# A change to a kernel

A Trainium2 kernel in raw Bass. Each change is traced through the code before it is run; then its result is given, and at the end why.

## The inputs

The reference program's inputs, by name, type and shape:

~~~text
x: float32 [2, 1024, 256]
ctx_1024: float32 [2, 77, 256]
mask_BxS2_if1: int32 [2, 77]
L0_attn_qW: float32 [4, 64, 64]
L0_attn_qb: float32 [4, 64]
L0_attn_kW: float32 [4, 64, 64]
L0_attn_kb: float32 [4, 64]
L0_attn_vW: float32 [4, 64, 64]
L0_attn_vb: float32 [4, 64]
L0_attn_oW: float32 [4, 64, 64]
L0_attn_ob: float32 [4, 64]
L0_attn_J: float32 [256]
L0_xattn_W0: float32 [256, 256]
L0_xattn_W1: float32 [256, 256]
L0_ffn_w1: float32 [8, 256, 1024]
L0_ffn_b1: float32 [8, 1024]
L0_ffn_w2: float32 [8, 1024, 256]
L0_ffn_b2: float32 [8, 256]
L1_attn_A_param: float32 [256]
L1_attn_B_vec: float32 [256]
L1_attn_C_vec: float32 [256]
L1_attn_D_vec: float32 [256]
L1_attn_W_proj: float32 [256, 256]
L1_attn_b_proj: float32 [256]
L1_attn_gamma: float32 [256]
L1_attn_beta: float32 [256]
L1_xattn_Wq: float32 [256, 256]
L1_xattn_bq: float32 [256]
L1_xattn_Wk: float32 [256, 256]
L1_xattn_bk: float32 [256]
L1_xattn_Wv: float32 [256, 256]
L1_xattn_bv: float32 [256]
L1_xattn_Wo: float32 [256, 256]
L1_xattn_bo: float32 [256]
L1_ffn_w_gate: float32 [768, 256]
L1_ffn_w_up: float32 [768, 256]
L1_ffn_w_down: float32 [256, 768]
~~~

## The kernel

This version passes the check below. Parts that the changes do not touch are left out, as marked.

~~~python
from contextlib import ExitStack
import concourse.bass as bass
import numpy as np
from concourse import mybir
F32 = mybir.dt.float32
F16 = mybir.dt.float16
BF16 = mybir.dt.bfloat16
I16 = mybir.dt.int16
U16 = mybir.dt.uint16
I32 = mybir.dt.int32
ACT = mybir.ActivationFunctionType
ALU = mybir.AluOpType
AX = mybir.AxisListType
MAXABS = bass.bass_isa.ReduceOp.absmax
P = 128
B, L, D = 2, 1024, 256
T = B * L // P
TB = T // B
KD = D // P
H, DH = 16, 16
NP = H // 2
UN = B * NP
NQ = 4
DQ = D // NQ
LC = 77
E, FF = 8, 1024
FT = FF // P
TE = T // E
# ... lines 29 to 43 left out
LN_A, LN_B, LN_C, LN_E, LN_F = 0, 8, 8 + G4, 8 + 3 * G4 + E, 9 + 4 * G4 + E
# ... lines 45 to 52 left out
HT = 13
# ... lines 54 to 79 left out
def decoder(nc, a, out):
    w_kept = nc.dram_tensor("w_kept", (P, 18, D), F32, kind="Internal").ap()
    with ExitStack() as ctx:
        sems = {}
        def sem(name):
            if name not in sems:
                sems[name] = ctx.enter_context(nc.semaphore(name))
            return sems[name]
        WORDS = 53200
        arena = ctx.enter_context(nc.sbuf_tensor("arena", [P, WORDS], F32))
        PS = ctx.enter_context(nc.psum_tensor("banks", [P, 8, 512], F32))
# ... lines 91 to 108 left out
        ident = keep(P)
# ... lines 110 to 126 left out
        vraw = keep(P)
        vecT = keep(E * FT + 6 * KD)
        b1T = vecT[:, 0:E * FT].rearrange("p (e k) -> p e k", e=E)
        convA, convB, convC, convD, bqT, bkT = (vecT[:, E * FT + KD * i:E * FT + KD * i + KD] for i in range(6))
# ... lines 131 to 146 left out
        Wmem = l0x(2, KD, D)
        WoRaw = Wmem[:, 0]
        vtmp = Wmem[:, 1]
        ctxv = l0x(B, D)
        ctxT = l0x(KD, B * LC)
        CWT = l0x(KD, 2, B * LC)
        Gm = l0x(B, LC)
        keepm = l0x(B * LC)
        maskb = l0x(B, LC, dt=BF16)
# ... lines 156 to 163 left out
        for _ in range(4):
            W1r.append(ring(KD, FF))
            W2r.append(ring(FT, D))
# ... lines 167 to 190 left out
        rden = [a5(NP, 4) for _ in range(2)]
# ... lines 192 to 196 left out
        hT = [mid(FT, TE * P) for _ in range(2)]
        b2b = mid(E, D)
# ... lines 199 to 204 left out
        ctxR = zz(B, KD, HEAD2 + LC + HEAD2)
        zz(B * KD * HC * LC - B * KD * (P + HEAD2))
# ... lines 207 to 209 left out
        Kbd = zz(KD, B, HC, LC)
        Vx = zz(B, KD, 2, P)
        zz(B * KD * 3 * P)
# ... lines 213 to 216 left out
        kTx = zz(B * LC)
        cb = at(28672, 28672 + 4 * LC * G4 + B * KD * HC * LC)
# ... lines 219 to 258 left out
        def bank(n, dt=F32):
            v = PS[:, n, :]
            return v if dt == F32 else v.bitcast(dt)
# ... lines 262 to 264 left out
        def _(sp):
# ... lines 266 to 269 left out
            for g in range(G4):
                sp.dma_start(X[:, 4 * g:4 * g + 4, :], xf[:, 4 * g:4 * g + 4, :]).then_inc(sem(f"x_in{g}"), 16)
                if g == 0:
                    for m, b in enumerate(("qb", "kb", "vb", "ob")):
                        sp.dma_start(braw[:, m].rearrange("p w o -> p (w o)"),
                                     row(a["L0_attn_" + b].rearrange("w o -> (w o)")).to_broadcast([P, D])).then_inc(sem("quat_b_in"), 16)
            sp.wait_ge(sem("ctx_zeroed"), 1)
            for b in range(B):
                sp.dma_start(ctxv[0:LC, b, :], a["ctx_1024"][b]).then_inc(sem("mem_in"), 16)
            sp.dma_start(vraw[0:E * FT], a["L0_ffn_b1"].rearrange("e (k p) -> (e k) p", p=P)).then_inc(sem("vec_in"), 16)
            for i, w in enumerate(("attn_A_param", "attn_B_vec", "attn_C_vec", "attn_D_vec", "xattn_bq", "xattn_bk")):
                sp.dma_start(vraw[E * FT + KD * i:E * FT + KD * i + KD], a["L1_" + w].rearrange("(k p) -> k p", p=P)).then_inc(sem("vec_in"), 16)
            for i in range(2):
                sp.dma_start(Wmem[:, i], a[f"L0_xattn_W{i}"].rearrange("(k p) d -> p k d", p=P)).then_inc(sem("mem_in"), 16)
            sp.dma_start(keepm.bitcast(I32), a["mask_BxS2_if1"].rearrange("b l -> (b l)").rearrange("(a n) -> a n", a=1)
                         .to_broadcast([P, B * LC])).then_inc(sem("mem_in"), 16)
# ... lines 286 to 319 left out
            for i, w in enumerate(("L1_attn_b_proj", "L1_attn_gamma", "L1_attn_beta", "L1_xattn_bo")):
                sp.dma_start(bc1[:, i], row(a[w]).to_broadcast([P, D])).then_inc(sem("l1_w_in"), 16)
            sp.dma_start(bvb, row(a["L1_xattn_bv"]).to_broadcast([P, D])).then_inc(sem("l1_w_in"), 16)
            sp.dma_start(b2b.rearrange("p e d -> p (e d)"), row(a["L0_ffn_b2"].rearrange("e d -> (e d)")).to_broadcast([P, E * D])).then_inc(sem("ffn_b_in"), 16)
            sp.wait_ge(sem("mem_cw"), KD)
# ... lines 325 to 342 left out
        def _(pool):
            pool.memset(ident, 0.0).then_inc(sem("const"), 1)
            pool.memset(ctxv.rearrange("p b d -> p (b d)"), 0.0).then_inc(sem("ctx_zeroed"), 1)
            pool.wait_ge(sem("const"), 1)
            pool.affine_select(out=ident, in_=ident, compare_op=ALU.not_equal, fill=1.0, base=0,
                               pattern=[[-1, P]], channel_multiplier=1).then_inc(sem("const"), 1)
            pool.wait_ge(sem("const"), 2)
            pool.tensor_copy(ident16, ident).then_inc(sem("const"), 1)
# ... lines 351 to 355 left out
            pool.memset(Gm.rearrange("p b l -> p (b l)"), 0.0).then_inc(sem("const"), 1)
            for w in range(2):
                pool.memset(VS[w].rearrange("p t h w -> p (t h w)"), 0.0).then_inc(sem("const"), 1)
            def ln_power(step, n, at=0):
                pool.wait_ge(sem("ln_stat"), step + 1)
                pool.tensor_scalar(veps[:, at:at + n], mv[:, at:at + n, 1], LN_EPS, None, ALU.add).then_inc(sem("ln_eps"), 1)
                pool.wait_ge(sem("ln_eps"), step + 1)
                pool.tensor_tensor(rstd[:, at:at + n], veps[:, at:at + n], expo[:, at:at + n], ALU.pow).then_inc(sem("ln_rstd"), 1)
            def low_part(t):
                pool.wait_ge(sem("qn"), t + 1)
                pool.wait_ge(sem("qk_hi"), t + 1)
                u0 = NP * (t // TB)
                src = qn[t % 2].rearrange("p m c d -> p m (c d)").rearrange("p m (u w) -> p m u w", u=NP)
                for m in range(2):
                    hi, lo = (QKH[:, m, u0:u0 + NP, t % TB, part, :] for part in range(2))
# ... lines 371 to 398 left out
            def late_low(t):
                pool.wait_ge(sem("qn"), t + 1)
                u0 = NP * (t // TB)
                src = qn[t % 2].rearrange("p m c d -> p m (c d)").rearrange("p m (u w) -> p m u w", u=NP)
                for m in range(2):
                    hi, lo = (QKH[:, m, u0:u0 + NP, t % TB, part, :] for part in range(2))
                    ins = pool.tensor_tensor(lo, src[:, m], hi, ALU.subtract)
                ins.then_inc(sem("qk_lo"), 1)
            def x_plus_bias(g):
                pool.wait_ge(sem("x_tr"), 4 * g + 4)
                pool.tensor_tensor(X[:, 4 * g:4 * g + 4, :], X[:, 4 * g:4 * g + 4, :],
                                   bq4[:, 3:4, :].to_broadcast([P, 4, D]), ALU.add).then_inc(sem("x_plus_bo"), 1)
# ... lines 411 to 434 left out
            def rows_kept(part, s, base, step, sign):
                for q in range(2):
                    v = vmask[:, part, 4 * q + s:4 * q + s + 1]
                    ins = pool.affine_select(out=v, in_=v, compare_op=ALU.is_ge, fill=0.0, base=base + step * q, pattern=[[1, 1]],
# ... lines 439 to 451 left out
            def x_plus_b2(e):
                pool.wait_ge(sem("xg_tr"), FFN_X + e // 2 + 1)
                pool.tensor_tensor(X[:, 2 * e:2 * e + 2, :], X[:, 2 * e:2 * e + 2, :],
                                   b2b[:, e:e + 1, :].to_broadcast([P, 2, D]), ALU.add).then_inc(sem("x_plus_b2"), 1)
# ... lines 456 to 459 left out
            def x_plus_bproj(g):
                pool.wait_ge(sem("ln_c"), 2 * g + 2)
                pool.tensor_tensor(XB3[g], X[:, 4 * g:4 * g + 4, :], bc1[:, 0:1, :].to_broadcast([P, 4, D]), ALU.add).then_inc(sem("x3_plus"), 1)
            def x_plus_beta(g):
                pool.tensor_tensor(XG[g], X[:, 4 * g:4 * g + 4, :], bc1[:, 2:3, :].to_broadcast([P, 4, D]), ALU.add).then_inc(sem("x3_plus"), 1)
            def x_plus_bo(g):
                pool.wait_ge(sem("xg_tr"), XA_N[g] + 1)
                pool.tensor_tensor(X[:, 4 * g:4 * g + 4, :], X[:, 4 * g:4 * g + 4, :],
                                   bc1[:, 3:4, :].to_broadcast([P, 4, D]), ALU.add).then_inc(sem("x_plus_box"), 1)
            def weights(n):
                pool.wait_ge(sem("xa_rs"), n + 1)
                pool.tensor_tensor(Ex[n % 4], Ex[n % 4], rdx[:, n % 4, :, None].to_broadcast([P, HC, LC]), ALU.mult).then_inc(sem("xa_w"), 1)
            for e in range(E - 2):
# ... lines 473 to 475 left out
                if e == 1:
                    for n in range(4, E):
# ... lines 478 to 489 left out
            ln_power(LN_CN[E - 2], 2, 4)
            pool.wait_ge(sem("ln_c"), E - 1)
# ... lines 492 to 495 left out
            for n in range(UX):
                if n + 2 < UX:
                    weights(n + 2)
                if n == 0:
                    ln_power(LN_CN[E - 1], 2, 4)
# ... lines 501 to 504 left out
                for step in XA_LN.get(n, ()):
                    ln_power(step, 4)
# ... lines 507 to 520 left out
        def _(act):
            act.dma_start(Jb, row(a["L0_attn_J"]).to_broadcast([P, D])).then_inc(sem("j_in"), 16)
# ... lines 523 to 536 left out
            def v_evac(t):
                act.wait_ge(sem("v_mm"), t + 1)
                act.activation(VV[:, NP * (t // TB):NP * (t // TB) + NP, t % TB, :],
                               bank(3 + 2 * (t % 2))[:, 0:D].rearrange("p (u w) -> p u w", u=NP), ACT.Copy).then_inc(sem("v_evac"), 1)
# ... lines 541 to 551 left out
            def high(t):
                act.wait_ge(sem("qn"), t + 1)
                u0 = NP * (t // TB)
                act.activation(QKH[:, :, u0:u0 + NP, t % TB, 0, :],
                               qn[t % 2].rearrange("p m c d -> p m (c d)").rearrange("p m (u w) -> p m u w", u=NP), ACT.Copy).then_inc(sem("qk_hi"), 1)
            act.wait_ge(sem("const"), 9)
            x_evac(0)
            for t in range(HT):
# ... lines 560 to 567 left out
                v_evac(t)
# ... lines 569 to 586 left out
            act.wait_ge(sem("mem_ctxT"), 1)
            act.wait_ge(sem("pv_done"), TB * UN)
            for b in range(B):
                rows = ctxT[:, :, LC * b:LC * b + LC]
# ... lines 591 to 604 left out
            def mem_exp(hop, s):
                t0, t1 = MEM_SETS[s]
                act.wait_ge(sem("mem_d"), MEM_AT[hop, s] + 1)
                for t in range(t0, t1):
                    at = 2 * LC * (t - t0) + LC * hop
# ... lines 610 to 643 left out
            act.wait_ge(sem("vec_T"), 1)
            act.activation(sc[:, 20:22], convA, ACT.Sigmoid).then_inc(sem("conv_a"), 1)
            xT_evac(FFN_X, 0)
            act.sem_inc(sem("ffn_h_free"), FT)
            def expert_gelu(e, slot, y_count):
                for f in range(FT):
# ... lines 650 to 793 left out
        def _(dve):
# ... lines 795 to 819 left out
            def mask():
                dve.wait_ge(sem("mem_in"), 16 * 5)
                link(dve.tensor_scalar(maskb.rearrange("p b l -> p (b l)"), keepm.bitcast(I32), 0.0, MASKED, ALU.is_equal, ALU.mult))
                dve.tensor_scalar(keepm, maskb.rearrange("p b l -> p (b l)"), 0.0, -1.0, ALU.is_equal, ALU.mult).then_inc(sem("mem_mask"), 1)
# ... lines 824 to 830 left out
            def normed(t):
# ... lines 832 to 836 left out
                dve.tensor_tensor(qn[t % 2], qk_sb[t], nrm[t % 2][:, :, None, :].to_broadcast([P, 2, NQ, DQ]), ALU.mult).then_inc(sem("qn"), 1)
            def low_part(t):
                dve.wait_ge(sem("qn"), t + 1)
                u0 = NP * (t // TB)
                src = qn[t % 2].rearrange("p m c d -> p m (c d)").rearrange("p m (u w) -> p m u w", u=NP)
                hi, lo = (QKH[:, :, u0:u0 + NP, t % TB, part, :] for part in range(2))
                link(dve.tensor_copy(hi, src))
                dve.tensor_tensor(lo, src, hi, ALU.subtract).then_inc(sem("qk_lo"), 1)
            def stage_queries(u):
                w = u % 2
                if u == NP:
# ... lines 848 to 862 left out
            def stage_values(u):
                w = u % 2
                if u == NP:
                    dve.wait_ge(sem("v_evac"), T)
                if u == 0:
                    dve.wait_ge(sem("j_exp"), 1)
                    dve.wait_ge(sem("const"), 9)
                    dve.wait_ge(sem("v_evac"), TB)
                    dve.tensor_scalar(bq4[:, 2], bq4[:, 2], ec, None, ALU.mult)
                    for v in range(2):
                        ins = dve.tensor_scalar(VS[v][:, :, :, DH:DH + 1], ones[:, 0:1, None, None].to_broadcast([P, TB, 2, 1]), ec, None, ALU.mult)
# ... lines 874 to 876 left out
                for h in range(2):
                    bias = bq4[:, 2, 2 * DH * (u % NP) + DH * h:2 * DH * (u % NP) + DH * h + DH]
                    ins = dve.scalar_tensor_tensor(VS[w][:, :, h, 0:DH], VV[:, u, :, DH * h:DH * h + DH], ec,
                                                   bias[:, None, :].to_broadcast([P, TB, DH]), ALU.mult, ALU.add)
                ins.then_inc(sem("vs"), 1)
            def quantised(n, part):
                s6 = slice(6 * n, 6 * n + 6)
                w = wq[:, s6].rearrange("p k (j i) -> p (k j) i", i=BLK)
                wi = wint[:, s6].rearrange("p k (j i) -> p (k j) i", i=BLK)
                s, r = (v[:, s6].rearrange("p k j -> p (k j)") for v in (wsc, wrc))
                if part == 0:
                    dve.wait_ge(sem(("w_gate_raw", "w_up_raw", "w_down_raw")[n]), 16)
                    link(dve.tensor_reduce(s, w, AX.X, ALU.max, apply_absolute_value=True))
                    link(dve.tensor_scalar(s, s, float(np.float32(1) / np.float32(7)), 1e-12, ALU.mult, ALU.max))
                elif part == 1:
                    link(dve.reciprocal(r, s))
                    link(dve.tensor_tensor(wi, w, r[:, :, None].to_broadcast([P, 48, BLK]), ALU.mult))
                else:
                    dve.tensor_tensor(w, wi, s[:, :, None].to_broadcast([P, 48, BLK]), ALU.mult).then_inc(sem("w_deq"), 1)
            def late_x(t):
                dve.wait_ge(sem("x_tr"), t + 1)
                dve.tensor_copy(xTs[t % 2], bank(7)[:, 0:D].rearrange("p (k n) -> p k n", k=KD)).then_inc(sem("xT"), 1)
            def late_biased(t):
                dve.wait_ge(sem("qk_mm"), t + 1)
                dve.tensor_tensor(qk_sb[t].rearrange("p m c d -> p (m c d)"), bank(7), bq4[:, 0:2].rearrange("p m d -> p (m d)"),
                                  ALU.add).then_inc(sem("qk_biased"), 1)
            def late_qn(t):
                y, v = nrm[t % 2].rearrange("p m d -> p (m d)"), n2[t % 2].rearrange("p m d -> p (m d)")
                w = sq[t % 2][:, 0:2 * DQ]
                dve.wait_ge(sem("n2"), t + 1)
                dve.wait_ge(sem("qk_lo"), t - 1)
                link(dve.tensor_scalar(v, v, 1.0 / QK_UP ** 2, QUAT_EPS / QK_UP ** 2, ALU.mult, ALU.add))
                link(dve.tensor_scalar(y.bitcast(I32), v.bitcast(I32), -0.5, float(RSQRT_SEED), ALU.mult, ALU.add))
                for _ in range(3):
                    link(dve.scalar_tensor_tensor(w, y, -0.5, y, ALU.mult, ALU.mult))
                    link(dve.tensor_tensor(w, w, v, ALU.mult))
                    link(dve.scalar_tensor_tensor(y, w, 1.5, y, ALU.add, ALU.mult))
                link(dve.tensor_tensor(qn[t % 2], qk_sb[t], nrm[t % 2][:, :, None, :].to_broadcast([P, 2, NQ, DQ]), ALU.mult))
                u0 = NP * (t // TB)
                dve.tensor_copy(QKH[:, :, u0:u0 + NP, t % TB, 0, :],
                                qn[t % 2].rearrange("p m c d -> p m (c d)").rearrange("p m (u w) -> p m u w", u=NP)).then_inc(sem("qn"), 1)
            def late_v(t):
                dve.wait_ge(sem("v_mm"), t + 1)
                dve.tensor_copy(VV[:, NP * (t // TB):NP * (t // TB) + NP, t % TB, :],
                                bank(7)[:, 0:D].rearrange("p (u w) -> p u w", u=NP)).then_inc(sem("v_evac"), 1)
            def stats(tiles, at=0):
                view, n = tiles
                for j in range(n):
                    ins = dve.bn_stats(bstat[:, at + j, :], view(j))
                link(ins)
                for j in range(n):
                    ins = dve.bn_aggr(mv[:, at + j, :], bstat[:, at + j, :])
                return ins
            def normalise(src, dst, n, at=0):
                for j in range(n):
                    ins = dve.tensor_scalar(dst(j), src(j), mv[:, at + j, 0:1], rstd[:, at + j:at + j + 1], ALU.subtract, ALU.mult)
                return ins
            def pair(q):
                t = TB * (q // 4) + q % 4
                return lambda j: X[:, t + 4 * j, :]
            def first_heads(q, part):
                dve.wait_ge(sem("o_tr"), 2 * q + part + 1)
                if part == 0 and q >= 2:
                    dve.wait_ge(sem("at_tr"), q - 1)
                o = bank(7).rearrange("p (u j w) -> p u j w", u=4, j=4)
                link(dve.reciprocal(rden0, o[:, :, :, DH]))
                for half in range(2):
                    ins = dve.tensor_tensor(ATT0[q % 2][:, half, P * part:P * part + P].rearrange("p (u h d) -> p u h d", u=4, h=2),
                                            o[:, :, half::2, 0:DH], rden0[:, :, half::2, None].to_broadcast([P, 4, 2, DH]), ALU.mult)
                link(ins)
                dve.sem_inc(sem("att"), 1)
            def first_turned(q):
                dve.wait_ge(sem("at_tr"), q + 1)
                dve.tensor_copy(OT0.rearrange("p h k n -> p (h k n)"), bank(7)).then_inc(sem("oT"), 1)
            def out_residual(r, b):
                t = TB * (r // 4) + r % 4
                dve.wait_ge(sem("wo_mm"), r + 1)
                dve.wait_ge(sem("x_plus_bo"), G4 if r >= 4 else 2)
                xv = X[:, t:t + 5:4, :]
                link(dve.tensor_tensor(xv, bank(b).rearrange("p (h d) -> p h d", h=2), xv, ALU.add))
                stats((pair(r), 2), 2 * (r % 2)).then_inc(sem("ln_stat"), 1)
# ... lines 958 to 963 stand in the diff
                    stage_keys(u + 1)
                    stage_values(u + 1)
                if 1 <= u <= 9:
                    quantised((u - 1) // 3, (u - 1) % 3)
                late = HT + u // 2
                if late < T and u % 2 == 0:
                    late_x(late)
                if late < T and u % 2 == 1:
                    late_biased(late)
                if u < HT - TB:
                    late_qn(TB + u)
                if u in (HT - TB, HT - TB + 1):
# ... lines 976 to 981 stand in the diff
                        if q >= 1:
                            out_norm(q - 1)
                        first_heads(q, 0)
                        first_heads(q, 1)
                    else:
                        first_turned(q)
                        out_residual(q, 7)
                dve.wait_ge(sem("pv_done"), TB * u + TB)
                dve.tensor_copy(OSB[:, u], bank(6)).then_inc(sem("o_evac"), 1)
                if u == HT - TB:
# ... lines 992 to 1012 stand in the diff
                    normed(TB - 1)
                if t == TB + 1:
                    low_part(TB - 1)
                    stage_queries(0)
                if t == TB + 2:
                    stage_keys(0)
                if t == TB + 3:
                    stage_values(0)
            for u in range(UN):
                attn_unit(u)
            for q in range(4, 8 + 3):
                if q < 8:
                    dve.wait_ge(sem("o_tr"), q + 5)
                    if q >= 6:
                        dve.wait_ge(sem("at_tr"), q - 1)
                    o = PS[:, 2 * (q % 2):2 * (q % 2) + 2, :].rearrange("p a b -> p (a b)").rearrange("p (u j w) -> p u j w", u=NP, j=4)
                    link(dve.reciprocal(rden[q % 2], o[:, :, :, DH]))
                    for half in range(2):
                        ins = dve.tensor_tensor(ATT[q % 2][:, half].rearrange("p (u h d) -> p u h d", u=NP, h=2),
                                                o[:, :, half::2, 0:DH], rden[q % 2][:, :, half::2, None].to_broadcast([P, NP, 2, DH]), ALU.mult)
                    ins.then_inc(sem("att"), 1)
                if q == 5:
                    out_norm(3)
                if 6 <= q < 8 + 2:
                    out_residual(q - 2, 6 + q % 2)
                if q >= 7:
                    out_norm(q - 3)
            def mem_lowest(hop, s):
                t0, t1 = MEM_SETS[s]
                dve.wait_ge(sem("mem_h" if hop else "mem_s"), s + 1)
                dve.tensor_reduce(memS[:, 0, t0:t1],
                                  bank(2 + s)[:, 0:2 * LC * (t1 - t0)].rearrange("p (j i l) -> p j i l", i=2, l=LC)[:, :, hop, :],
                                  AX.X, ALU.min).then_inc(sem("mem_d"), 1)
            def mem_weights(hop, s):
                t0, t1 = MEM_SETS[s]
                dve.wait_ge(sem("mem_e"), MEM_AT[hop, s] + 1)
                link(dve.reciprocal(memS[:, 2, t0:t1], memS[:, 1, t0:t1]))
                dve.tensor_tensor(memE[:, t0:t1, :], memE[:, t0:t1, :], memS[:, 2, t0:t1, None].to_broadcast([P, t1 - t0, LC]),
                                  ALU.mult).then_inc(sem("mem_w"), 1)
            def mem_summed(s):
                t0, t1 = MEM_SETS[s]
                dve.wait_ge(sem("mem_wtr"), MEM_AT[1, s] + 1)
                w = memT[0:LC, P * t0:P * t1]
                dve.tensor_tensor(w, bank(1)[0:LC, 0:P * (t1 - t0)], w, ALU.add).then_inc(sem("mem_wsum"), 1)
            def mem_residual(g):
                dve.wait_ge(sem("mem_o"), g + 1)
                xv = X[:, 4 * g:4 * g + 4, :]
                b0 = MEM_OUT[g][0]
                dve.scalar_tensor_tensor(xv.rearrange("p t d -> p (t d)"), xv.rearrange("p t d -> p (t d)"), 2.0,
                                         PS[:, b0:b0 + 2, :].rearrange("p a b -> p (a b)"), ALU.mult, ALU.add).then_inc(sem("mem_y"), 1)
            def mem_stats(g):
                dve.wait_ge(sem("mem_y"), g + 1)
                stats((lambda j: X[:, 4 * g + j, :], 4), 4 * (g % 2)).then_inc(sem("ln_stat"), 1)
            def mem_norm(g):
                dve.wait_ge(sem("ln_rstd"), LN_B + g + 1)
                view = lambda j: X[:, 4 * g + j, :]
                normalise(view, view, 4, 4 * (g % 2)).then_inc(sem("ln_b"), 1)
            mem_lowest(0, 0)
            mem_lowest(0, 1)
            mem_weights(0, 0)
            mem_lowest(0, 2)
            mem_weights(0, 1)
            mem_lowest(0, 3)
            mem_weights(0, 2)
            mem_lowest(1, 0)
            mem_weights(0, 3)
            mem_lowest(0, 4)
            mem_weights(1, 0)
            mem_lowest(1, 1)
            mem_weights(0, 4)
            mem_lowest(0, 5)
            mem_weights(1, 1)
            mem_summed(0)
            mem_weights(0, 5)
            mem_lowest(1, 2)
            mem_summed(1)
            mem_lowest(1, 3)
            mem_weights(1, 2)
            mem_weights(1, 3)
# ... lines 1092 to 1113 left out
            for c in range(KD):
                dve.wait_ge(sem("l1_k_mm"), 1)
                link(dve.tensor_scalar(kTx, bank(6)[:, D * c:D * c + B * LC], bkT[:, c:c + 1], -DH ** -0.5, ALU.add, ALU.mult))
                for h in range(HC):
                    ins = dve.tensor_scalar(Kbd[:, c, :, h, :], kTx.rearrange("p (b l) -> p b l", b=B), hmask[:, h:h + 1], None, ALU.mult)
                link(ins)
            dve.sem_inc(sem("l1_kv"), 1)
            def value_rows(i):
                dve.wait_ge(sem("l1_v_mm"), i + 1)
                v = vtmp.rearrange("p k d -> p (k d)").rearrange("p (b k h d) -> p b k h d", b=B, k=KD, h=HC)
                link(dve.tensor_tensor(vtmp, bank(V_BANK[i]).rearrange("p (b d) -> p b d", b=B), bvb[:, None, :].to_broadcast([P, B, D]), ALU.add))
                for b in range(B):
                    for k in range(KD):
                        ins = dve.tensor_tensor(Vx[:, b, k, i].rearrange("p (h d) -> p h d", h=HC), v[:, b, k],
                                                vmask[:, i, :, None].to_broadcast([P, HC, DH]), ALU.mult)
                link(ins)
                dve.sem_inc(sem("l1_kv"), 1)
            def powers():
                dve.wait_ge(sem("conv_a"), 1)
                for k in range(KD):
                    dve.memset(Apow[:, k, 0:1], 1.0)
                    ins = dve.tensor_tensor_scan(Apow[:, k, 1:L], sc[:, 20 + k:21 + k].to_broadcast([P, L - 1]),
                                                 ones.to_broadcast([P, L - 1]), 1.0, ALU.mult, ALU.mult)
# ... lines 1137 to 1141 left out
            def convolved(g, k, part):
# ... lines 1143 to 1145 left out
                if part == 0:
# ... lines 1147 to 1150 left out
                    link(dve.tensor_tensor_scan(r, ones.to_broadcast([P, 4 * P]), conv_z, carry[:, k:k + 1] if g % 2 else 0.0, ALU.mult, ALU.add))
# ... lines 1152 to 1198 left out
            def x_norm(step, g):
                dve.wait_ge(sem("ln_rstd"), step + 1)
# ... lines 1201 to 1207 left out
            for e in range(1, E - 2):
# ... lines 1209 to 1224 left out
            expert_stats(E - 2, 4)
            expert_norm(E - 2, 4)
# ... lines 1227 to 1273 left out
            expert_stats(E - 1, 4)
            lowest(4)
            expert_norm(E - 1, 4)
# ... lines 1277 to 1390 left out
                stats((lambda j: X[:, t + j, :], n), FINAL_AT[i]).then_inc(sem("ln_stat"), 1)
            def final_norm(i):
                t, n = FINAL[i]
                view = lambda j: X[:, t + j, :]
                dve.wait_ge(sem("ln_rstd"), LN_F + i + 1)
                normalise(view, view, n, FINAL_AT[i]).then_inc(sem("ln_f"), 1)
            for i in range(len(FINAL)):
                t = FINAL[i][0]
                final_sum(i)
                for q in range(t + 8, min(t + 12, T)) if t % 4 == 0 else ():
                    f_round(q)
                if t < T - 2:
                    final_norm(i)
            final_norm(len(FINAL) - 2)
            final_norm(len(FINAL) - 1)
        @block.tensor
        def _(pe):
            pe.wait_ge(sem("const"), 9)
            def x_turn(t):
                pe.wait_ge(sem(f"x_in{t // 4}"), 16)
                if t >= 2:
                    pe.wait_ge(sem("xT"), t - 1)
                for k in range(KD):
                    mm = pe.transpose(bank(t % 2)[:, P * k:P * k + P], X[:, t, P * k:P * k + P], ident)
                mm.then_inc(sem("x_tr"), 1)
            def project(t):
                pe.wait_ge(sem("xT"), t + 1)
                if t >= 2:
                    pe.wait_ge(sem("qk_biased"), t - 1)
                    pe.wait_ge(sem("v_evac"), t - 1)
                pb = 2 + 2 * (t % 2)
                for k in range(KD):
                    mm = pe.matmul(bank(pb), xTs[t % 2][:, k], Wq4[:, k, 0:2, :].rearrange("p m d -> p (m d)"), start=(k == 0), stop=(k == KD - 1))
                mm.then_inc(sem("qk_mm"), 1)
                for k in range(KD):
                    mm = pe.matmul(bank(pb + 1)[:, 0:D], xTs[t % 2][:, k], Wq4[:, k, 2, :], start=(k == 0), stop=(k == KD - 1))
                mm.then_inc(sem("v_mm"), 1)
            def scores(n):
                u, kt, half = n // (2 * TB), n // 2 % TB, n % 2
                if n % (2 * TB) == 0:
                    pe.wait_ge(sem("q_turned"), 16 * u + 16)
                    pe.wait_ge(sem("k_turned"), 16 * u + 16)
                if n >= 3:
                    pe.wait_ge(sem("exp_done"), n - 2)
                for h in range(2):
                    mm = pe.matmul(bank(2 * (n % 3) + h), KT[u % 2][64 * h:64 * h + 64, P * kt:P * kt + P],
                                   QT[u % 2][64 * h:64 * h + 64, 512 * half:512 * half + 512], start=True, stop=True)
                mm.then_inc(sem("qk_done"), 1)
            def values(u, kt):
                w = u % 2
                pe.wait_ge(sem("exp_done"), 2 * (TB * u + kt) + 2)
                if kt == 0:
                    pe.wait_ge(sem("vs"), u + 1)
                    if u >= 1:
                        pe.wait_ge(sem("o_evac"), u)
                for h in range(2):
                    for half in range(2):
                        j = 2 * h + half
                        mm = pe.matmul(PS[32 * j:32 * j + 32, 6, :], VS[w][:, kt, h, :], PT[kt % 2][:, half, h, :],
                                       start=(kt == 0), stop=(kt == TB - 1))
                mm.then_inc(sem("pv_done"), 1)
            def late_turn(t):
                pe.wait_ge(sem("v_evac"), t)
                for k in range(KD):
                    mm = pe.transpose(bank(7)[:, P * k:P * k + P], X[:, t, P * k:P * k + P], ident)
                mm.then_inc(sem("x_tr"), 1)
            def late_project(t, k, m):
                x = xTs[t % 2]
                if m == 0 and k == 0:
                    pe.wait_ge(sem("xT"), t + 1)
                if m == 2 and k == 0:
                    pe.wait_ge(sem("qk_biased"), t + 1)
                c = D * (m % 2)
                mm = pe.matmul(bank(7)[:, c:c + D], x[:, k], Wq4[:, k, m, :], start=(k == 0), stop=(k == KD - 1))
                if k == KD - 1 and m >= 1:
                    mm.then_inc(sem(("qk_mm", "v_mm")[m - 1]), 1)
            def first_turn(q, part):
                if part:
                    pe.wait_ge(sem("att"), 2 * q + 1)
# ... lines 1470 to 1476 stand in the diff
                mm.then_inc(sem("o_tr"), 1)
            def first_att_turn(q):
                pe.wait_ge(sem("att"), 2 * q + 2)
                for n in range(4):
                    mm = pe.transpose(bank(7)[:, P * n:P * n + P], ATT0[q % 2][:, n // 2, P * (n % 2):P * (n % 2) + P], ident)
                mm.then_inc(sem("at_tr"), 1)
            def first_proj(q, half, k):
                if half == 0 and k == 0:
                    pe.wait_ge(sem("oT"), q + 1)
                mm = pe.matmul(bank(7)[:, D * half:D * half + D], OT0[:, half, k], Wq4[:, k, 3, :], start=(k == 0), stop=(k == KD - 1))
                if half == 1 and k == KD - 1:
                    mm.then_inc(sem("wo_mm"), 1)
            def first_out(q, step):
                if step in (0, 5):
                    first_turn(q, step // 5)
                if step == 9:
# ... lines 1493 to 1498 stand in the diff
                        if n < 2 * TB * UN:
                            scores(n)
                    late, step = HT + u // 2, TB * (u % 2) + kt
                    if late < T and step == 0:
                        late_turn(late)
# ... lines 1504 to 1509 stand in the diff
            pe.wait_ge(sem("quat_w"), 1)
            pe.wait_ge(sem("quat_w_upper"), 1)
            for t in range(HT):
# ... lines 1513 to 1543 stand in the diff
                scores(n)
            for u in range(UN):
                attn_unit(u)
            def out_turn(q):
                b, i = q // 4, q % 4
                if q == 4:
                    pe.wait_ge(sem("o_evac"), UN)
                if q >= 6:
                    pe.wait_ge(sem("att"), q + 3)
                for n in range(NP):
                    mm = pe.transpose(PS[:, 2 * (q % 2) + n // 4, P * (n % 4):P * (n % 4) + P], OSB[:, NP * b + n, P * i:P * i + P], ident)
                mm.then_inc(sem("o_tr"), 1)
            def att_turn(q):
                pe.wait_ge(sem("att"), q + 5)
                if q >= 6:
                    pe.wait_ge(sem("oT"), q - 1)
                for n in range(4):
                    mm = pe.transpose(bank(4 + q % 2)[:, P * n:P * n + P], ATT[q % 2][:, n // 2, P * (n % 2):P * (n % 2) + P], ident)
                mm.then_inc(sem("at_tr"), 1)
            def out_proj(q):
                pe.wait_ge(sem("oT"), q + 1)
                if q == 5:
                    pe.wait_ge(sem("ln_stat"), LN_A + 4)
                if q >= 6:
                    pe.wait_ge(sem("ln_stat"), LN_A + q - 1)
                for half in range(2):
                    for k in range(KD):
                        mm = pe.matmul(bank(6 + q % 2)[:, D * half:D * half + D], OT[q % 2][:, half, k], Wq4[:, k, 3, :], start=(k == 0), stop=(k == KD - 1))
                mm.then_inc(sem("wo_mm"), 1)
            out_turn(4)
            for q in range(4, 8 + 1):
                if q + 1 < 8:
                    out_turn(q + 1)
                if q < 8:
                    att_turn(q)
                if q >= 5:
                    out_proj(q - 1)
            def x_group_turn(ready, n, turn, g, b0=0, lag=0):
                pe.wait_ge(sem(ready), n)
                if turn > lag:
                    pe.wait_ge(sem("xgT"), turn - lag)
                for k in range(KD):
                    for j in range(4):
                        mm = pe.transpose(bank(b0 + k)[:, P * j:P * j + P], X[:, 4 * g + j, P * k:P * k + P], ident)
                mm.then_inc(sem("xg_tr"), 1)
            def l1_turn(n):
                pe.wait_ge(sem("l1_w_in"), 16 * 9)
                if n == 4:
                    pe.wait_ge(sem("l1_wo_in"), 16)
                if n == 2:
                    pe.wait_ge(sem("mem_wT"), NS)
                if n >= 3:
                    pe.wait_ge(sem("l1_wT"), n)
                src = l1raw[n] if n < 4 else WoRaw
                for k in range(KD):
                    for m in range(KD):
                        mm = pe.transpose(bank(L1_BANK[n])[:, D * k + P * m:D * k + P * m + P], src[:, m, P * k:P * k + P], ident)
                mm.then_inc(sem("l1_wtr"), 1)
            def mem_scores(s):
                t0, t1 = MEM_SETS[s]
                b, cols = t0 // TB, 2 * LC * (t1 - t0)
                pe.wait_ge(sem("xgT"), MEM_X + (t1 - 1) // 4 + 1)
                if s in (2, 3):
                    pe.wait_ge(sem("l1_wT"), s - 1)
                if s >= 4:
                    pe.wait_ge(sem("ln_stat"), LN_A + s + 3)
                if s == 0:
                    pe.wait_ge(sem("magic"), 2)
                pe.matmul(bank(2 + s)[:, 0:cols].rearrange("p (n l) -> p n l", l=LC), ones_b[0:1, :],
                          maskb[0:1, b:b + 1, :].to_broadcast([1, 2 * (t1 - t0), LC]), start=True, stop=False)
                for t in range(t0, t1):
                    o = bank(2 + s)[:, 2 * LC * (t - t0):2 * LC * (t - t0) + 2 * LC].rearrange("p (i l) -> p i l", i=2)
                    for k in range(KD):
                        mm = pe.matmul(o, XT[:, k, P * t:P * t + P], CWT[:, k, :, LC * b:LC * b + LC], start=False,
                                       stop=(t == t1 - 1 and k == KD - 1))
                mm.then_inc(sem("mem_s"), 1)
            def mem_hop(s):
                t0, t1 = MEM_SETS[s]
                pe.wait_ge(sem("mem_g"), 1)
                pe.wait_ge(sem("mem_wT"), s + 1)
                for t in range(t0, t1):
                    at = 2 * LC * (t - t0) + LC
                    mm = pe.matmul(bank(2 + s)[:, at:at + LC], memT[0:LC, P * t:P * t + P], Gm[0:LC, t0 // TB, :], start=False, stop=True, skip_group_check=True)
                mm.then_inc(sem("mem_h"), 1)
            def mem_turn(hop, s):
                t0, t1 = MEM_SETS[s]
                pe.wait_ge(sem("mem_w"), MEM_AT[hop, s] + 1)
                if s == 0:
                    pe.wait_ge(sem("xgT"), MEM_X + G4)
                else:
                    pe.wait_ge(sem("mem_wsum" if hop else "mem_wT"), s)
                for t in range(t0, t1):
                    mm = pe.transpose(bank(hop)[0:LC, P * (t - t0):P * (t - t0) + P], memE[:, t, :], ident)
                mm.then_inc(sem("mem_wtr"), 1)
            def mem_output(g):
# ... lines 1639 to 1644 left out
                for j in range(4):
                    mm = pe.matmul(PS[:, b0 + j // 2, D * (j % 2):D * (j % 2) + D], memT[0:LC, P * (4 * g + j):P * (4 * g + j) + P],
                                   ctxv[0:LC, g // 2, :], start=True, stop=True)
# ... lines 1648 to 1684 left out
            def context_keys():
                pe.wait_ge(sem("mem_y"), G4 - 1)
                for c in range(KD):
                    for k in range(KD):
                        mm = pe.matmul(bank(6)[:, D * c:D * c + B * LC], WkT[:, k, P * c:P * c + P], ctxT[:, k, :], start=(k == 0), stop=(k == KD - 1))
                mm.then_inc(sem("l1_k_mm"), 1)
            def context_values(i):
                pe.wait_ge(sem("ctx_rep"), B)
                if i == 1:
                    pe.wait_ge(sem("l1_kv"), 1)
                for b in range(B):
# ... lines 1696 to 1706 left out
            def hidden(e):
# ... lines 1708 to 1710 left out
                for f in range(FT):
# ... lines 1712 to 1717 left out
            def output(e, tiles=range(TE)):
# ... lines 1719 to 1723 left out
                if e == E - 1:
# ... lines 1725 to 1727 left out
                for j in tiles:
                    for f in range(FT):
                        mm = pe.matmul(bank(Y_BANK[e])[:, D * j:D * j + D], hT[e % 2][:, f, P * j:P * j + P], W2r[r][:, f, :],
                                       start=(f == 0), stop=(f == FT - 1))
# ... lines 1732 to 1761 left out
            def x_turn4(g):
# ... lines 1763 to 1771 left out
                for k in range(KD):
                    for j in range(4):
                        mm = pe.transpose(bank(6 + k)[:, P * j:P * j + P], X[:, 4 * g + j, P * k:P * k + P], ident)
# ... lines 1775 to 1781 left out
            def xa_scores(n):
# ... lines 1783 to 1786 left out
                if n == 0:
                    pe.wait_ge(sem("ffn_h_free"), FT * (E + 1))
# ... lines 1789 to 1795 left out
            def p_turn(n):
# ... lines 1797 to 1799 left out
                else:
                    pe.wait_ge(sem("ffn_y_free"), E + 1)
                    pe.wait_ge(sem("proj_y"), 3)
                e = Ex[n % 4].rearrange("p h l -> p (h l)")
                for c in range(HP):
                    pe.transpose(bank(4)[:, P * c:P * c + P], e[:, P_AT[c]:P_AT[c] + P], ident)
                pe.transpose(bank(5)[0:64, 0:P], e[:, SEAM:SEAM + 64], ident)
                at = SEAM + HP * LC
                mm = pe.matmul(bank(5)[64:128, 0:P], e[:, at:at + 64], ident, start=True, stop=True)
# ... lines 1809 to 1838 left out
            def wq_turn(n):
# ... lines 1840 to 1845 left out
                for j in range(4):
# ... lines 1847 to 1853 left out
                    mm = pe.transpose(bank(n % 2)[:, P * j:P * j + P], src, ident)
# ... lines 1855 to 1883 left out
            for n in range(1, UX):
# ... lines 1885 to 1892 left out
                if n == 2:
                    pe.wait_ge(sem("proj_y"), 3)
                    x_group_turn("ln_c", E, CONV_N[3], 3, b0=6)
# ... lines 1896 to 1912 left out
            def x_top():
                pe.wait_ge(sem("x_amax"), 1)
                pe.transpose(bank(2)[0:1, 0:P], sc[:, 0:1], ident).then_inc(sem("x_amax_row"), 1)
# ... lines 1916 to 1939 left out
            for n in range(WARMING):
                pe.matmul(bank(7)[:, 0:D], ident, wdT[:, n % IC, :], start=True, stop=True)
# ... lines 1942 to 1959 left out
def kernel(**inputs):
# ... lines 1961 to 1968 left out
    out = nc.dram_tensor("out_x", (B, L, D), F32, kind="ExternalOutput").ap()
# ... lines 1970 to 1972 left out
~~~

## The check

Each version is built for the chip and then run in the instruction-level simulator with its race detector on. The run must end, and the outputs must be finite and agree with the reference within bounds. A version can fail by a data race, a semaphore race, a deadlock, NaN or inf, wrong values, a read of memory that it has not written, or a refusal by the build. The simulator fills memory that was never written with NaN and refuses most reads of bytes that still belong to an earlier tile.

## Change 1, to the kernel above

~~~diff
--- before.py
+++ after.py
@@ -958,6 +958,19 @@
             def out_norm(r):
                 dve.wait_ge(sem("ln_rstd"), LN_A + r + 1)
                 normalise(pair(r), pair(r), 2, 2 * (r % 2)).then_inc(sem("ln_a"), 1)
+            def context_turned():
+                mask()
+                dve.wait_ge(sem("vec_tr"), 1)
+                dve.tensor_copy(ctxT, bank(7)[:, 0:KD * B * LC].rearrange("p (k l) -> p k l", k=KD)).then_inc(sem("mem_ctxT"), 1)
+                dve.tensor_copy(vecT, bank(7)[:, KD * B * LC:KD * B * LC + E * FT + 6 * KD]).then_inc(sem("vec_T"), 1)
+            def context_hops(k):
+                dve.wait_ge(sem("mem_mask"), 1)
+                dve.wait_ge(sem("mem_cw_mm"), k + 1)
+                dve.tensor_tensor(CWT[:, k], bank(7)[:, 0:2 * B * LC].rearrange("p (i l) -> p i l", i=2),
+                                  keepm[:, None, :].to_broadcast([P, 2, B * LC]), ALU.mult).then_inc(sem("mem_cw"), 1)
+            def context_gram():
+                dve.wait_ge(sem("mem_g_mm"), 1)
+                dve.tensor_copy(Gm[0:LC], bank(7)[0:LC, 0:B * LC].rearrange("p (b l) -> p b l", b=B)).then_inc(sem("mem_g"), 1)
             def attn_unit(u):
                 if u + 1 < UN:
                     stage_queries(u + 1)
@@ -976,6 +989,12 @@
                     late_qn(HT if u == HT - TB else T - 1)
                 if late < T and u % 2 == 1:
                     late_v(late)
+                if u == NP - 2:
+                    context_turned()
+                    context_hops(0)
+                if u == NP - 1:
+                    context_hops(1)
+                    context_gram()
                 if u >= NP:
                     q = (u - NP) // 2
                     if u % 2 == 0:
@@ -992,21 +1011,6 @@
                     late_qn(T - 2)
             for t in range(HT):
                 biased(t)
-                if t == 4:
-                    mask()
-                    dve.wait_ge(sem("mem_ctx_tr"), 1)
-                    dve.tensor_copy(ctxT, bank(6)[:, 0:KD * B * LC].rearrange("p (k l) -> p k l", k=KD)).then_inc(sem("mem_ctxT"), 1)
-                    dve.wait_ge(sem("vec_tr"), 1)
-                    dve.tensor_copy(vecT, bank(7)[:, 0:E * FT + 6 * KD]).then_inc(sem("vec_T"), 1)
-                if t == 6:
-                    dve.wait_ge(sem("mem_mask"), 1)
-                    for k in range(KD):
-                        dve.wait_ge(sem("mem_cw_mm"), k + 1)
-                        dve.tensor_tensor(CWT[:, k], bank(6 + k)[:, 0:2 * B * LC].rearrange("p (i l) -> p i l", i=2),
-                                          keepm[:, None, :].to_broadcast([P, 2, B * LC]), ALU.mult).then_inc(sem("mem_cw"), 1)
-                if t == 8:
-                    dve.wait_ge(sem("mem_g_mm"), 1)
-                    dve.tensor_copy(Gm[0:LC], bank(6)[0:LC, 0:B * LC].rearrange("p (b l) -> p b l", b=B)).then_inc(sem("mem_g"), 1)
                 if 2 <= t <= TB:
                     normed(t - 2)
                 if t == TB:
@@ -1470,7 +1474,7 @@
                 elif q:
                     pe.wait_ge(sem("ln_stat"), LN_A + q)
                 else:
-                    pe.wait_ge(sem("v_evac"), T)
+                    pe.wait_ge(sem("mem_g"), 1)
                     pe.wait_ge(sem("o_evac"), NP)
                 for n in range(4):
                     mm = pe.transpose(bank(7)[:, P * n:P * n + P], OSB[:, 4 * part + n, P * q:P * q + P], ident)
@@ -1493,6 +1497,40 @@
                     first_att_turn(q)
                 if 11 <= step < 15:
                     first_proj(q, (step - 11) // 2, (step - 11) % 2)
+            def context_turn():
+                pe.wait_ge(sem("mem_in"), 16 * 5)
+                pe.wait_ge(sem("v_evac"), T)
+                for k in range(KD):
+                    for b in range(B):
+                        pe.transpose(bank(7)[:, B * LC * k + LC * b:B * LC * k + LC * b + LC], ctxv[0:LC, b, P * k:P * k + P], ident[0:LC, 0:LC])
+                pe.wait_ge(sem("vec_in"), 16 * 7)
+                nv = E * FT + 6 * KD
+                pe.transpose(bank(7)[:, KD * B * LC:KD * B * LC + nv], vraw[0:nv, :], ident[0:nv, 0:nv]).then_inc(sem("vec_tr"), 1)
+            def context_hop(k, hop):
+                if hop == 0:
+                    pe.wait_ge(sem("mem_cw") if k else sem("vec_T"), 1)
+                    pe.wait_ge(sem("mem_ctxT"), 1)
+                for m in range(KD):
+                    mm = pe.matmul(bank(7)[:, B * LC * hop:B * LC * hop + B * LC], Wmem[:, hop, m, P * k:P * k + P], ctxT[:, m, :],
+                                   start=(m == 0), stop=(m == KD - 1))
+                if hop == 1:
+                    mm.then_inc(sem("mem_cw_mm"), 1)
+            def context_gram():
+                pe.wait_ge(sem("mem_cw"), KD)
+                for b in range(B):
+                    for k in range(KD):
+                        mm = pe.matmul(bank(7)[0:LC, LC * b:LC * b + LC], ctxT[:, k, LC * b:LC * b + LC], CWT[:, k, 1, LC * b:LC * b + LC],
+                                       start=(k == 0), stop=(k == KD - 1))
+                mm.then_inc(sem("mem_g_mm"), 1)
+            def context_step(step):
+                if step == 0:
+                    context_turn()
+                if step in (4, 5):
+                    context_hop(0, step - 4)
+                if step in (9, 10):
+                    context_hop(1, step - 9)
+                if step == 13:
+                    context_gram()
             def attn_unit(u):
                 for kt in range(TB):
                     for n in range(2 * (TB * u + kt) + 3, 2 * (TB * u + kt) + 5):
@@ -1504,6 +1542,8 @@
                     values(u, kt)
                     if late < T and step in SPREAD:
                         late_project(late, *SPREAD[step])
+                    if NP - 2 <= u < NP:
+                        context_step(step)
                     if u >= NP:
                         first_out((u - NP) // 2, TB * (u % 2) + kt)
             x_turn(0)
@@ -1513,31 +1553,6 @@
                 if t + 1 < HT:
                     x_turn(t + 1)
                 project(t)
-                if t == 3:
-                    pe.wait_ge(sem("mem_in"), 16 * 5)
-                    for k in range(KD):
-                        for b in range(B):
-                            mm = pe.transpose(bank(6)[:, B * LC * k + LC * b:B * LC * k + LC * b + LC], ctxv[0:LC, b, P * k:P * k + P], ident[0:LC, 0:LC])
-                    mm.then_inc(sem("mem_ctx_tr"), 1)
-                    pe.wait_ge(sem("vec_in"), 16 * 7)
-                    nv = E * FT + 6 * KD
-                    pe.transpose(bank(7)[:, 0:nv], vraw[0:nv, :], ident[0:nv, 0:nv]).then_inc(sem("vec_tr"), 1)
-                if t == 5:
-                    pe.wait_ge(sem("mem_ctxT"), 1)
-                    pe.wait_ge(sem("vec_T"), 1)
-                    for k in range(KD):
-                        for hop in range(2):
-                            for m in range(KD):
-                                mm = pe.matmul(bank(6 + k)[:, B * LC * hop:B * LC * hop + B * LC], Wmem[:, hop, m, P * k:P * k + P], ctxT[:, m, :],
-                                               start=(m == 0), stop=(m == KD - 1))
-                        mm.then_inc(sem("mem_cw_mm"), 1)
-                if t == 7:
-                    pe.wait_ge(sem("mem_cw"), KD)
-                    for b in range(B):
-                        for k in range(KD):
-                            mm = pe.matmul(bank(6)[0:LC, LC * b:LC * b + LC], ctxT[:, k, LC * b:LC * b + LC], CWT[:, k, 1, LC * b:LC * b + LC],
-                                           start=(k == 0), stop=(k == KD - 1))
-                    mm.then_inc(sem("mem_g_mm"), 1)
             pe.wait_ge(sem("qk_biased"), HT)
             pe.wait_ge(sem("v_evac"), HT)
             for n in range(3):
~~~

### Trace

1. Hunks in diff order.
 - DVE gains `context_turned`, `context_hops(k)` and `context_gram`, touching bank 7, `ctxT`, `vecT`, `CWT`, `Gm`, `keepm` and semaphores `mem_ctxT`, `vec_T`, `mem_cw`, `mem_g`.
 - DVE `attn_unit` calls them at u=6 and u=7.
 - The DVE blocks at t=4, 6, 8 (banks 6 and 7) go, with `mem_ctx_tr`.
 - PE `first_turn` for q=0, part 0 waits on `mem_g` ≥ 1 instead of `v_evac` ≥ T.
 - PE gains `context_turn`, `context_hop`, `context_gram` and `context_step`, on bank 7.
 - PE `attn_unit` calls `context_step(step)` for u=6, 7.
 - The PE blocks at t=3, 5, 7 go.

2. Shapes. `KD * B * LC` is 2·2·77 = 308 columns and `E * FT + 6 * KD` is 76, so the shared tile ends at column 384 of 512. A hop pair fills 2·154 = 308 columns and the gram 154. Every output fits one bank. The transposes have 77 or 76 input partitions with a matching identity slice. DVE reads PSUM through one tensor input, and the other input, `keepm`, is in SBUF. All operands are legal.

3. Is bank 7 free at u=6? `late = HT + u // 2` gives 13 for u=0,1, 14 for u=2,3, 15 for u=4,5 and 16 for u=6, which fails `late < T`. The last late reader is `late_v(15)` at u=5, which brings `v_evac` to 16. `context_turn` waits `v_evac` ≥ 16 before its first write. Closed.

4. Inputs of step 0. `mem_in` counts 2 context loads, 2 `Wmem` loads and 1 mask: 5·16 = 80, as waited in full. `vec_in` counts 1+6 = 7 loads, 112, also in full. The single `vec_tr` increment sits on the last transpose. The Trainium skill's TensorE page says matmuls complete in program order, so it covers the four context transposes too. Dropping `mem_ctx_tr` loses nothing.

5. First hop, u=6 kt=4. Could it overwrite the vector columns or `ctxT` source before DVE has read them? It waits `vec_T` ≥ 1, raised by the second copy, and `mem_ctxT` ≥ 1, raised by the first. Both DVE reads of bank 7 are finished and `ctxT` is landed. Hop 1 at kt=5 writes columns 154:308. Each accumulation group closes before the next `start=True`, so cleared written-bits cost no sum. `mem_cw_mm` becomes 1.

6. DVE `context_hops(0)` waits `mem_mask` and `mem_cw_mm` ≥ 1, then raises `mem_cw` to 1. PE at u=7, step 9 (kt=1), waits `mem_cw` ≥ 1 before rewriting bank 7; step 10 gives `mem_cw_mm` 2. DVE at u=7 raises `mem_cw` to 2, and PE at step 13 waits for 2 before the gram. So both the bank and the two halves of `CWT` are ordered. `context_gram` on DVE waits `mem_g_mm` and raises `mem_g`.

7. Next user of bank 7: `first_turn(0, 0)` at u=8 step 0, which waits `mem_g` ≥ 1. That implies the gram, which follows `v_evac` ≥ 16 on the same PE queue. The removed wait is covered.

8. Does DVE block PE in a cycle? In u=6, DVE stages unit 7 first, then `late_qn(15)`, then waits for PE step 5. PE up to kt=5 issues scores to n = 2·53+4 = 110, all in unit 6, whose turns were staged in DVE unit 5. `values(6,0)` needs `vs` ≥ 7 and `o_evac` ≥ 6, both raised in DVE unit 5 or before. At kt=6, `scores(112)` needs unit 7's turns, staged before the context calls. PE thus reaches step 5 and DVE is released, then waits `pv_done` ≥ 56.

9. In u=7, DVE stages unit 8, runs `quantised(2, 0)`, and waits for steps 10 and 13. PE step 8 needs `o_evac` ≥ 7, raised at the end of DVE unit 6. Steps up to 13 use scores to n = 2·61+4 = 126, still unit 7. Unit 8's staging needs the late tiles, whose last `qn` came at u=6. No cycle among the printed lines.

10. Moved reads elsewhere. `maskb` and `keepm` are written once at u=6; `mem_scores` comes after attention, gated by later DVE work. The ACT waits on `mem_ctxT` and `vec_T` also stand after attention (`pv_done` ≥ TB·UN follows directly). The `Gm` memset is counted in `const`, and PE waits `const` ≥ 9 first, so DVE's `Gm` copy follows it.

11. SP has `sp.wait_ge(sem("mem_cw"), KD)` after the L1 bias and `b2b` loads. `mem_cw` reached 2 at t=6 before and now does so in unit 7. It still protects `Wmem`, since `mem_cw` 2 follows every hop matmul. Would anything SP issues behind it be needed by units 0 to 7, such as the transfers raising `q_turned` or `w_down_raw`? Those issuing lines are left out. Printed lines show no such cycle, and the wait stands behind loads used only in the FFN and in layer 1, which suggests late work follows it.

12. `Wmem`, `vraw` and `keepm` stay live longer. Their printed reuses are `WoRaw`, held by the `mem_cw` wait, and `vtmp`, written by DVE after `l1_v_mm`. The `arena` layout behind `l0x` and `keep` is left out.

13. Forecast: the riskiest new access is the first hop's overwrite of bank 7, closed by the paired `vec_T` and `mem_ctxT` waits. The residual danger is the SP queue stalling behind the later `mem_cw`, which would be a deadlock. The printed lines favour a pass.

Verdict before the run: it passes the check (chance of passing: 70 in 100).

### Result

The version passed the check. It also gave the right result on a Trainium2 chip.

## Why change 1 passed

A near version failed with a data race:

~~~text
PsumBankConflict: PSUM bank conflict (core 0): DVE READ(banks) and the earlier PE WRITE(banks) both use PSUM bank 7, partitions 0-31, and nothing orders them: the earlier instruction is PE instruction #505 and engine DVE is only synchronized with PE instructions through #504.
Prior Instruction I-5272 :  PE Matmult wait:S[vec_in]>=112 out=[dt.float32@banks_set+3892:[[4096, 128], [1, 76]]] in=[dt.float32@arena_set+4096:[[53200, 76], [1, 76]], dt.float32@arena_set+4570:[[53200, 76], [1, 128]]] start_tensor_calc=True stop_tensor_calc=True is_transpose=True tile_size=(128, 128) tile_position=(0, 0)  update:S[vec_tr]++1
[cut]
~~~

From that version to this one:

~~~diff
--- before.py
+++ after.py
@@ -961,7 +961,6 @@
             def context_turned():
                 mask()
-                dve.wait_ge(sem("mem_ctx_tr"), 1)
+                dve.wait_ge(sem("vec_tr"), 1)
                 dve.tensor_copy(ctxT, bank(7)[:, 0:KD * B * LC].rearrange("p (k l) -> p k l", k=KD)).then_inc(sem("mem_ctxT"), 1)
-                dve.wait_ge(sem("vec_tr"), 1)
                 dve.tensor_copy(vecT, bank(7)[:, KD * B * LC:KD * B * LC + E * FT + 6 * KD]).then_inc(sem("vec_T"), 1)
             def context_hops(k):
@@ -1504,6 +1503,5 @@
                 for k in range(KD):
                     for b in range(B):
-                        mm = pe.transpose(bank(7)[:, B * LC * k + LC * b:B * LC * k + LC * b + LC], ctxv[0:LC, b, P * k:P * k + P], ident[0:LC, 0:LC])
-                mm.then_inc(sem("mem_ctx_tr"), 1)
+                        pe.transpose(bank(7)[:, B * LC * k + LC * b:B * LC * k + LC * b + LC], ctxv[0:LC, b, P * k:P * k + P], ident[0:LC, 0:LC])
                 pe.wait_ge(sem("vec_in"), 16 * 7)
                 nv = E * FT + 6 * KD
~~~

The easiest place to break was the new sharing of bank 7. The old kernel transposed the context into bank 6 and the vectors into bank 7. Now the context fills columns 0 to 307 of bank 7 and the vector transpose writes columns 308 to 383.

In the near version DVE began the `ctxT` copy after `mem_ctx_tr`, raised before the vector transpose. The message names PE #505 as that transpose: it updates `vec_tr`, and its output starts at 3892 = 7·512 + 308. DVE was synchronized only through #504. The reader is likely the `ctxT` copy. The columns are disjoint, but the message flags the bank and partitions 0-31. The skill's PSUM page agrees: two engines on one bank and quadrant collide, even at disjoint columns.

Here `dve.wait_ge(sem("vec_tr"), 1)` stands before both copies. Its increment is on the last transpose, and PE matmuls complete in program order, so all five writes are finished.

Afterwards, the first hop pair waits for `vec_T` and `mem_ctxT`, the second for `mem_cw` ≥ 1, the gram for `mem_cw` ≥ 2, and `first_turn` for `mem_g`. `v_evac` ≥ 16 protects the first write. Each handover of the bank is therefore ordered.

The trace in hindsight. The forecast was right. Step 4 came closest to deciding it: one `vec_tr` covers the four context transposes as well. It treated this as data completion only and never asked whether DVE could read bank 7 during the vector transpose, the near version's fault. Steps 3, 5, 6 and 7 close the other handovers, and their counts hold.

Step 10 is loose: "`pv_done` ≥ TB·UN follows directly" is true of the ACT wait on `mem_ctxT` only; the `vec_T` wait is printed later, before `convA` is read.

Steps 11 and 12 rested on left-out SP and arena lines, and step 10 on left-out `const` increments. The passing run shows no deadlock from the later `mem_cw` wait and no reported race from the longer-lived buffers.

To carry over. When results from two PSUM banks are packed into disjoint columns of one bank and quadrant, check that the reader of the first result waits for the other TensorE write to that bank too, not only for the write of its own columns, or that TensorE waits for that reader before the other write.
